# Stack of attention and feed-forward blocks over eight sequences

A Trainium2 kernel in Tile, and a series of changes to it. Each change is traced through the code, then its result is given.

The kernel keeps eight sequences resident in SBUF and runs nine layers over them, attention in items of one batch and one group of four heads, feed-forward in items of one batch. Each step of the last loop sorts units by key: `a` of the current item, `b` of the one before, `c` of the one two back, and `pre` of the next. TensorE writes scores, projections and transposes into three two-bank "sc" tiles and the single-bank "mm" and "o" tiles of PSUM, while ScalarE, VectorE and GpSimd evacuate, mask, exponentiate, normalise and add bias rows. Weights come by DMA on the sync queue into pools of one or two slots per tag, loaded during the layer before, the first layer's ahead of the loop. The framework derives the waits for data from reads and writes, gives a tile its slot at its first write, and keeps the first writes of one tag in code order.

## The inputs

The reference program's inputs, by name, type and shape:

~~~text
x: float32 [8, 512, 256]
ctx_1024: float32 [8, 512, 256]
L0_xattn_swq: float32 [256, 256]
L0_xattn_sbq: float32 [256]
L0_xattn_swk: float32 [256, 256]
L0_xattn_sbk: float32 [256]
L0_xattn_swv: float32 [256, 256]
L0_xattn_sbv: float32 [256]
L0_xattn_swo: float32 [256, 256]
L0_xattn_sbo: float32 [256]
L0_xattn_cwq: float32 [256, 256]
L0_xattn_cbq: float32 [256]
L0_xattn_cwk: float32 [256, 256]
L0_xattn_cbk: float32 [256]
L0_xattn_cwv: float32 [256, 256]
L0_xattn_cbv: float32 [256]
L0_xattn_cwo: float32 [256, 256]
L0_xattn_cbo: float32 [256]
L0_xattn_w1: float32 [256, 1024]
L0_xattn_b1: float32 [1024]
L0_xattn_w2: float32 [1024, 256]
L0_xattn_b2: float32 [256]
L0_xattn_g1: float32 [256]
L0_xattn_be1: float32 [256]
L0_xattn_g2: float32 [256]
L0_xattn_be2: float32 [256]
L0_xattn_g3: float32 [256]
L0_xattn_be3: float32 [256]
L1_xattn_sa_q_W: float32 [256, 256]
L1_xattn_sa_q_b: float32 [256]
L1_xattn_sa_k_W: float32 [256, 256]
L1_xattn_sa_k_b: float32 [256]
L1_xattn_sa_v_W: float32 [256, 256]
L1_xattn_sa_v_b: float32 [256]
L1_xattn_ca_q_W: float32 [256, 256]
L1_xattn_ca_q_b: float32 [256]
L1_xattn_ca_k_W: float32 [256, 256]
L1_xattn_ca_k_b: float32 [256]
L1_xattn_ca_v_W: float32 [256, 256]
L1_xattn_ca_v_b: float32 [256]
L1_xattn_m_Wq: float32 [16, 16, 256]
L1_xattn_m_bq: float32 [16, 16]
L1_xattn_m_Wk: float32 [16, 16, 256]
L1_xattn_m_bk: float32 [16, 16]
L1_xattn_m_Wv: float32 [16, 16, 256]
L1_xattn_m_bv: float32 [16, 16]
L1_xattn_m_Wo: float32 [256, 256]
L1_xattn_m_bo: float32 [256]
L1_xattn_c_Wq: float32 [16, 16, 256]
L1_xattn_c_bq: float32 [16, 16]
L1_xattn_c_Wk: float32 [16, 16, 256]
L1_xattn_c_bk: float32 [16, 16]
L1_xattn_c_Wv: float32 [16, 16, 256]
L1_xattn_c_bv: float32 [16, 16]
L1_xattn_c_Wo: float32 [256, 256]
L1_xattn_c_bo: float32 [256]
L1_xattn_ff_W1: float32 [1024, 256]
L1_xattn_ff_b1: float32 [1024]
L1_xattn_ff_W2: float32 [256, 1024]
L1_xattn_ff_b2: float32 [256]
L1_xattn_ln1_g: float32 [256]
L1_xattn_ln1_b: float32 [256]
L1_xattn_ln2_g: float32 [256]
L1_xattn_ln2_b: float32 [256]
L1_xattn_ln3_g: float32 [256]
L1_xattn_ln3_b: float32 [256]
L2_xattn_Wq: float32 [256, 256]
L2_xattn_Wkv: float32 [512, 256]
L2_xattn_Wo: float32 [256, 256]
L2_xattn_bo: float32 [256]
L2_xattn_ln_q_g: float32 [256]
L2_xattn_ln_q_b: float32 [256]
L2_xattn_ln_kv_g: float32 [256]
L2_xattn_ln_kv_b: float32 [256]
L2_xattn_W1: float32 [1024, 256]
L2_xattn_b1: float32 [1024]
L2_xattn_W2: float32 [256, 1024]
L2_xattn_b2: float32 [256]
L3_xattn_Wq: float32 [256, 256]
L3_xattn_bq: float32 [256]
L3_xattn_Wk: float32 [256, 256]
L3_xattn_bk: float32 [256]
L3_xattn_Wv: float32 [256, 256]
L3_xattn_bv: float32 [256]
L3_xattn_Wo: float32 [256, 256]
L3_xattn_bo: float32 [256]
L3_xattn_gamma: float32 [256]
L3_xattn_beta: float32 [256]
~~~

## The kernel

This version passes the check below.

~~~python
from contextlib import ExitStack
import numpy as np
import concourse.bass as bass
import concourse.tile as tile
from concourse import mybir
from concourse.masks import make_identity
from concourse._compat import with_exitstack
F32 = mybir.dt.float32
AF = mybir.ActivationFunctionType
ALU = mybir.AluOpType
AX = mybir.AxisListType
P = 128
NB = 8
S = 512
D = 256
H = 16
E = 16
G = 4
FF = 1024
WIN = 64
EPS = 1e-5
NEG = -1.0e30
NT = S // P
ND = D // P
NF = FF // P
@with_exitstack
def blocks_kernel(ctx: ExitStack, tc: tile.TileContext, t: dict, out: bass.AP):
    nc = tc.nc
    PSUM = bass.MemoryType.PSUM
    const = ctx.enter_context(tc.tile_pool(name="const", bufs=1))
    one = ctx.enter_context(tc.tile_pool(name="one", bufs=1))
    two = ctx.enter_context(tc.tile_pool(name="two", bufs=2))
    three = ctx.enter_context(tc.tile_pool(name="three", bufs=3))
    ps_sc = ctx.enter_context(tc.tile_pool(name="ps_sc", bufs=3, space=PSUM))
    ps_one = ctx.enter_context(tc.tile_pool(name="ps_one", bufs=1, space=PSUM))
    n_made = [0]
    def make(pool, shape, tag):
        n_made[0] += 1
        return pool.tile(shape, F32, tag=tag, name=f"{tag}_{n_made[0]}")
    def scores(name="sc"):
        return make(ps_sc, [P, 2, 512], "sc")
    x = [const.tile([P, NT, D], F32, tag=f"x{b}", name=f"x{b}") for b in range(NB)]
    ctxT = const.tile([P, NB, ND, S], F32, tag="ctxT", name="ctxT")
    for b in range(NB):
        nc.sync.dma_start(out=x[b], in_=t["x"][b].rearrange("(c p) d -> p c d", p=P))
    ident = const.tile([P, P], F32, tag="ident", name="ident")
    make_identity(nc, ident)
    eps = const.tile([P, 1], F32, tag="eps", name="eps")
    nc.gpsimd.memset(eps, EPS)
    def masked(tag, n, base, channel, step, base2=None):
        m = const.tile([P, n], F32, tag=tag, name=tag)
        nc.gpsimd.memset(m, 0.0)
        nc.gpsimd.affine_select(
            out=m, in_=m, pattern=[[step, n]], compare_op=ALU.is_ge, fill=NEG, base=base, channel_multiplier=channel
        )
        if base2 is not None:
            nc.gpsimd.affine_select(
                out=m, in_=m, pattern=[[-step, n]], compare_op=ALU.is_ge, fill=NEG, base=base2, channel_multiplier=-channel
            )
        return m
    maskA = {
        "causal": masked("mca", S, S - P, 1, -1),
        "window": masked("mwa", P + WIN, WIN, 1, -1, WIN - 1 - WIN),
    }
    maskB = {
        "causal": masked("mcb", P, 0, -1, 1),
        "window": masked("mwb", P + WIN, 0, -1, 1, WIN - 1),
    }
    pos = const.tile([P, S], F32, tag="pos", name="pos")
    nc.gpsimd.iota(pos, pattern=[[1, S]], base=-S // 2, channel_multiplier=0, allow_small_or_imprecise_dtypes=True)
    slopes = const.tile([P, 2 * G], F32, tag="slopes", name="slopes")
    nc.sync.dma_start(out=slopes, in_=t["slopes"])
    vaug, mpad = [], []
    for i in range(2):
        v = const.tile([P, NT, H, 32], F32, tag=f"vaug{i}", name=f"vaug{i}")
        nc.gpsimd.memset(v, 0.0)
        nc.gpsimd.memset(v[:, :, :, 0:1], 1.0)
        vaug.append(v)
        m = const.tile([P, NT, 4, 32], F32, tag=f"mpad{i}", name=f"mpad{i}")
        nc.gpsimd.memset(m, 0.0)
        mpad.append(m)
    def bc(row):
        return row.unsqueeze(1).to_broadcast([P, NT, D])
    def normalize(dst, src):
        st = make(two, [P, NT, 6], "st")
        mv = make(two, [P, NT, 2], "mv")
        for c in range(NT):
            nc.vector.bn_stats(out=st[:, c, :], in_=src[:, c, :])
            nc.vector.bn_aggr(out=mv[:, c, :], in_=st[:, c, :])
        sd = make(two, [P, NT], "sd")
        nc.scalar.activation(sd, mv[:, :, 1], AF.Sqrt, bias=eps)
        rs = make(two, [P, NT], "rs")
        nc.vector.reciprocal(rs, sd)
        for c in range(NT):
            nc.vector.tensor_scalar(
                dst[:, c, :], src[:, c, :], mv[:, c, 0:1], rs[:, c : c + 1], ALU.subtract, ALU.mult
            )
    def post_norm(b, g_row, b_row):
        normalize(x[b], x[b])
        nc.gpsimd.tensor_tensor(x[b], x[b], bc(g_row), ALU.mult)
        nc.gpsimd.tensor_tensor(x[b], x[b], bc(b_row), ALU.add)
    def transposed(dst, src, gain=None, shift=None):
        ps = scores()
        for d in range(ND):
            for c in range(NT):
                nc.tensor.transpose(ps[:, d, c * P : (c + 1) * P], src[:, c, d * P : (d + 1) * P], ident)
        if gain is None:
            nc.scalar.copy(dst, ps)
        else:
            for d in range(ND):
                nc.scalar.activation(
                    dst[:, d, :], ps[:, d, :], AF.Identity, bias=shift[:, d : d + 1], scale=gain[:, d : d + 1]
                )
    def token_major(lhsT, rhs, n):
        ps = scores().rearrange("p a (c d) -> p (a c) d", d=D)
        for c in range(NT):
            for k in range(n):
                nc.tensor.matmul(ps[:, c, :], lhsT(k, c), rhs(k), start=(k == 0), stop=(k == n - 1))
        return ps
    class Attention:
        def __init__(self, name, kind, kv, scale, norm_in=False, fold=False, bias_v=True, norm_out=True, last=False):
            self.name, self.kind, self.kv, self.scale = name, kind, kv, scale
            self.norm_in, self.fold, self.bias_v, self.norm_out, self.last = norm_in, fold, bias_v, norm_out, last
        def load(self):
            a = lambda k: t[f"{self.name}_{k}"]
            self.wq = make(two, [P, ND, G * P], "wq")
            self.wk = make(two, [P, ND, G * P], "wk")
            self.wv = make(two, [P, ND, D], "wv")
            self.wo = make(two, [P, ND, D], "wo")
            if not self.fold:
                nc.sync.dma_start(out=self.wq, in_=a("wq").rearrange("(c p) n -> p c n", p=P))
                nc.sync.dma_start(out=self.wk, in_=a("wk").rearrange("(c p) n -> p c n", p=P))
                nc.sync.dma_start(out=self.wv, in_=a("wv").rearrange("(c p) n -> p c n", p=P))
            nc.sync.dma_start(out=self.wo, in_=a("wo").rearrange("(c p) n -> p c n", p=P))
            n_rows, n_cols = a("rows").shape[0], a("cols").shape[1]
            self.rows = make(two, [P, 4, D], "rows")
            nc.sync.dma_start(out=self.rows[:, :n_rows, :], in_=a("rows").partition_broadcast(P))
            self.cols = make(two, [P, 16], "cols")
            nc.sync.dma_start(out=self.cols[:, :n_cols], in_=a("cols"))
        def prepare(self):
            if self.fold:
                self.fold_weights()
            else:
                nc.vector.tensor_scalar_mul(self.wq, self.wq, self.scale)
            nc.vector.tensor_scalar_mul(self.cols[:, 0:G], self.cols[:, 0:G], self.scale)
        def fold_weights(self):
            for i, (w, what) in enumerate(((self.wq, "q"), (self.wk, "k"), (self.wv, "v"))):
                n = D if what == "v" else G * P
                outer = make(two, [P, NT, D], "tmp")[:, 0:ND, :]
                nc.sync.dma_start(out=outer, in_=t[f"{self.name}_a{what}"].rearrange("(c p) n -> p c n", p=P))
                inner = make(two, [P, NT, D], "tmp").rearrange("p a d -> p (a d)")[:, 0 : ND * n]
                inner = inner.rearrange("p (c n) -> p c n", n=n)
                nc.sync.dma_start(out=inner, in_=t[f"{self.name}_m{what}"].rearrange("(c p) n -> p c n", p=P))
                own = self.cols[:, 2 * G + 2 * i : 2 * G + 2 * i + 2]
                ps = scores()
                for c in range(ND):
                    for k in range(ND):
                        nc.tensor.matmul(
                            ps[:, c, :n], outer[:, k, c * P : (c + 1) * P], inner[:, k, :], start=(k == 0), stop=(k == ND - 1)
                        )
                nc.scalar.activation(w, ps[:, :, :n], AF.Copy, scale=self.scale if what == "q" else 1.0)
                ps = make(ps_one, [P, 512], "mm")
                if what == "v":
                    spread = make(one, [P, ND, P], "spread")
                    for k in range(ND):
                        nc.vector.tensor_copy(spread[:, k, :], own[:, k : k + 1].to_broadcast([P, P]))
                    for k in range(ND):
                        nc.tensor.matmul(ps[:, :D], spread[:, k, :], inner[:, k, :], start=(k == 0), stop=(k == ND - 1))
                    nc.vector.tensor_tensor(self.rows[:, 0, :], ps[:, :D], self.rows[:, 0, :], ALU.add)
                else:
                    for g in range(G):
                        for k in range(ND):
                            nc.tensor.matmul(
                                ps[:, g : g + 1],
                                inner[:, k, g * P : (g + 1) * P],
                                own[:, k : k + 1],
                                start=(k == 0),
                                stop=(k == ND - 1),
                            )
                    cols = self.cols[:, i * G : (i + 1) * G]
                    nc.vector.tensor_tensor(cols, ps[:, :G], cols, ALU.add)
        def row(self, k):
            return self.rows[:, k if self.bias_v else k - 1, :]
        def pre(self, it):
            b, g = it.b, it.g
            units = []
            if g == 0:
                units.append(lambda: self.inputs_q(b))
                if self.kv == "ctx":
                    if self.name == "L0c":
                        units.append(lambda: self.inputs_ctx(b))
                elif self.kv == "norm":
                    units.append(lambda: self.inputs_norm(b))
                units.append(lambda: self.values(b))
            units.append(lambda: self.project(it))
            return units
        def inputs_q(self, b):
            self.xT = make(one, [P, ND, S], "xT")
            if self.norm_in:
                xn = make(two, [P, NT, D], "tmp")
                normalize(xn, x[b])
                transposed(self.xT, xn, self.cols[:, 8:10], self.cols[:, 10:12])
            else:
                transposed(self.xT, x[b])
            if self.kv == "x":
                self.kvT = self.xT
            elif self.kv == "ctx":
                self.kvT = ctxT[:, b]
            nc.gpsimd.tensor_tensor(x[b], x[b], bc(self.row(1)), ALU.add)
        def inputs_ctx(self, b):
            c = make(two, [P, NT, D], "tmp")
            nc.sync.dma_start(out=c, in_=t["ctx"][b].rearrange("(c p) d -> p c d", p=P))
            transposed(ctxT[:, b], c)
        def inputs_norm(self, b):
            c = make(two, [P, NT, D], "tmp")
            nc.sync.dma_start(out=c, in_=t["ctx"][b].rearrange("(c p) d -> p c d", p=P))
            normalize(c, c)
            self.kvT = make(one, [P, ND, S], "kvT")
            transposed(self.kvT, c, self.cols[:, 12:14], self.cols[:, 14:16])
        def values(self, b):
            kvT = self.kvT
            ps = token_major(lambda k, c: kvT[:, k, c * P : (c + 1) * P], lambda k: self.wv[:, k, :], ND)
            ps = ps.rearrange("p c (h e) -> p c h e", e=E)
            dst = vaug[b % 2][:, :, :, 1 : 1 + E]
            if self.bias_v:
                bv = self.rows[:, 0, :].rearrange("p (h e) -> p h e", e=E)
                for c in range(NT):
                    nc.vector.tensor_tensor(dst[:, c], ps[:, c], bv, ALU.add)
            else:
                for c in range(NT):
                    nc.vector.tensor_copy(dst[:, c], ps[:, c])
        def project(self, it):
            g = it.g
            it.v = vaug[it.b % 2]
            it.qT = make(three, [P, S], "qT")
            it.kT = make(three, [P, S], "kT")
            ps = scores()
            for i, (dst, w, src) in enumerate(((it.qT, self.wq, self.xT), (it.kT, self.wk, self.kvT))):
                for k in range(ND):
                    nc.tensor.matmul(
                        ps[:, i, :], w[:, k, g * P : (g + 1) * P], src[:, k, :], start=(k == 0), stop=(k == ND - 1)
                    )
                col = self.cols[:, i * G + g : i * G + g + 1]
                if self.kind == "window":
                    add = make(two, [P, NT, D], "tmp").rearrange("p a d -> p (a d)")[:, :S]
                    nc.gpsimd.tensor_scalar(add, pos, slopes[:, i * G + g : i * G + g + 1], col, ALU.mult, ALU.add)
                    nc.vector.tensor_tensor(dst, ps[:, i, :], add, ALU.add)
                else:
                    nc.scalar.activation(dst, ps[:, i, :], AF.Identity, bias=col)
        def a(self, it):
            it.m = mpad[it.n % 2]
            return [lambda c=c, p=p: self.maxima(it, c, p) for c in range(NT) for p in range(2)]
        def maxima(self, it, c, p):
            hi = S if self.kind == "full" else (c + 1) * P
            lo = max(0, c * P - WIN) if self.kind == "window" else 0
            n = hi - lo
            ps = scores()
            for j in range(2):
                r = 32 * (2 * p + j)
                nc.tensor.matmul(
                    ps[:, j, :n], it.qT[r : r + 32, c * P : (c + 1) * P], it.kT[r : r + 32, lo:hi], start=True, stop=True
                )
            if self.kind == "full":
                nc.vector.tensor_reduce(it.m[:, c, 2 * p : 2 * p + 2, 0], ps, AX.X, ALU.max)
                return
            mask = maskA[self.kind]
            width = mask.shape[1]
            for j in range(2):
                nc.vector.tensor_tensor_reduce(
                    out=ps[:, j, :n],
                    in0=ps[:, j, :n],
                    in1=mask[:, width - n : width],
                    scale=1.0,
                    scalar=-3.0e38,
                    op0=ALU.add,
                    op1=ALU.max,
                    accum_out=it.m[:, c, 2 * p + j, 0:1],
                )
        def b(self, it):
            units = [lambda: self.shift(it)]
            units += [lambda k=k, p=p: self.weigh(it, k, p) for k in range(NT) for p in range(2)]
            return units + [lambda: self.keep(it)]
        def shift(self, it):
            ps = make(ps_one, [P, 512], "mm")
            for c in range(NT):
                nc.tensor.transpose(ps[:, c * P : (c + 1) * P], it.m[:, c].rearrange("p h r -> p (h r)"), ident)
            nc.vector.tensor_tensor(it.qT, it.qT, ps, ALU.subtract)
            it.o = make(ps_one, [P, 512], "o")
        def weigh(self, it, k, p):
            lo = 0 if self.kind == "full" else k * P
            hi = min(S, lo + P + WIN) if self.kind == "window" else S
            n = hi - lo
            ps = scores()
            for j in range(2):
                r = 32 * (2 * p + j)
                nc.tensor.matmul(
                    ps[:, j, :n], it.kT[r : r + 32, k * P : (k + 1) * P], it.qT[r : r + 32, lo:hi], start=True, stop=True
                )
            if self.kind != "full":
                mask = maskB[self.kind]
                w = min(n, mask.shape[1])
                nc.vector.tensor_tensor(
                    ps[:, :, :w], ps[:, :, :w], mask[:, :w].unsqueeze(1).to_broadcast([P, 2, w]), ALU.add
                )
            e = make(two, [P, 2, S], "exp")
            nc.scalar.activation(e[:, :, :n], ps[:, :, :n], AF.Exp)
            for j in range(2):
                r = 32 * (2 * p + j)
                nc.tensor.matmul(
                    it.o[r : r + 32, lo:hi],
                    it.v[:, k, 4 * it.g + 2 * p + j, :],
                    e[:, j, :n],
                    start=(k == 0),
                    stop=(k == NT - 1),
                    skip_group_check=(self.kind == "window"),
                )
        def keep(self, it):
            it.oT = make(two, [P, S], "oT")
            nc.scalar.copy(it.oT, it.o)
        def c(self, it):
            units = [lambda: self.divide(it)]
            if it.g == G - 1:
                units += [lambda: self.outputs(it), lambda: self.residual(it), lambda: self.finish(it)]
            return units
        def divide(self, it):
            if it.g == 0:
                self.o = make(one, [P, NT, D], "otok")
            ps = make(ps_one, [P, 512], "mm")
            for c in range(NT):
                nc.tensor.transpose(ps[:, c * P : (c + 1) * P], it.oT[:, c * P : (c + 1) * P], ident)
            ps = ps.rearrange("p (c h r) -> p c h r", c=NT, r=32)
            inv = make(two, [P, NT, 4, 1], "inv")
            nc.vector.reciprocal(inv, ps[:, :, :, 0:1])
            dst = self.o.rearrange("p c (g h e) -> p g c h e", g=G, e=E)[:, it.g]
            nc.vector.tensor_tensor(dst, ps[:, :, :, 1 : 1 + E], inv.to_broadcast([P, NT, 4, E]), ALU.mult)
        def outputs(self, it):
            self.oT = make(one, [P, ND, S], "onT")
            transposed(self.oT, self.o)
        def residual(self, it):
            oT = self.oT
            ps = token_major(lambda k, c: oT[:, k, c * P : (c + 1) * P], lambda k: self.wo[:, k, :], ND)
            nc.vector.tensor_tensor(x[it.b], ps, x[it.b], ALU.add)
        def finish(self, it):
            if self.norm_out:
                post_norm(it.b, self.row(2), self.row(3))
            if self.last:
                nc.sync.dma_start(out=out[it.b].rearrange("(c p) d -> p c d", p=P), in_=x[it.b])
        def items(self):
            return [(b, g) for b in range(NB) for g in range(G)]
    class FeedForward:
        def __init__(self, name, func, norm_out=True):
            self.name, self.func, self.norm_out = name, func, norm_out
        def load(self):
            a = lambda k: t[f"{self.name}_{k}"]
            self.w1 = make(one, [P, ND, FF], "w1")
            self.w2 = make(one, [P, NF, D], "w2")
            nc.sync.dma_start(out=self.w1, in_=a("w1").rearrange("(c p) n -> p c n", p=P))
            nc.sync.dma_start(out=self.w2, in_=a("w2").rearrange("(c p) n -> p c n", p=P))
            n_rows = a("rows").shape[0]
            self.rows = make(two, [P, 4, D], "rows")
            nc.sync.dma_start(out=self.rows[:, :n_rows, :], in_=a("rows").partition_broadcast(P))
            self.cols = make(two, [P, 16], "cols")
            nc.sync.dma_start(out=self.cols[:, :NF], in_=a("cols"))
        def prepare(self):
            pass
        def pre(self, it):
            return [lambda: self.inputs(it)]
        def inputs(self, it):
            it.xT = make(one, [P, ND, S], "xT")
            transposed(it.xT, x[it.b])
            nc.gpsimd.tensor_tensor(x[it.b], x[it.b], bc(self.rows[:, 0, :]), ALU.add)
        def a(self, it):
            def first():
                it.hT = make(one, [P, NF, S], "hT")
            return [first] + [lambda f=f: self.up(it, f) for f in range(NF // 2)] + [lambda: self.down(it)]
        def up(self, it, f):
            ps = scores()
            for j in range(2):
                n = 2 * f + j
                for k in range(ND):
                    nc.tensor.matmul(
                        ps[:, j, :], self.w1[:, k, n * P : (n + 1) * P], it.xT[:, k, :], start=(k == 0), stop=(k == ND - 1)
                    )
                nc.scalar.activation(it.hT[:, n, :], ps[:, j, :], self.func, bias=self.cols[:, n : n + 1])
        def down(self, it):
            ps = token_major(lambda k, c: it.hT[:, k, c * P : (c + 1) * P], lambda k: self.w2[:, k, :], NF)
            nc.vector.tensor_tensor(x[it.b], ps, x[it.b], ALU.add)
        def b(self, it):
            return []
        def c(self, it):
            return [lambda: post_norm(it.b, self.rows[:, 1, :], self.rows[:, 2, :])] if self.norm_out else []
        def items(self):
            return [(b, 0) for b in range(NB)]
    class Item:
        pass
    layers = [
        Attention("L0s", "window", "x", E**-0.5),
        Attention("L0c", "full", "ctx", E**-0.5),
        FeedForward("L0f", AF.Gelu),
        Attention("L1s", "causal", "x", D**-0.5, fold=True),
        Attention("L1c", "full", "ctx", D**-0.5, fold=True),
        FeedForward("L1f", AF.Gelu),
        Attention("L2c", "full", "norm", E**-0.5, norm_in=True, bias_v=False, norm_out=False),
        FeedForward("L2f", AF.Silu, norm_out=False),
        Attention("L3c", "full", "ctx", E**-0.5, last=True),
    ]
    todo = []
    for i, layer in enumerate(layers):
        for n, (b, g) in enumerate(layer.items()):
            it = Item()
            it.b, it.g, it.n, it.layer, it.first = b, g, len(todo), layer, n == 0
            it.next = layers[i + 1] if n == 3 and i + 1 < len(layers) else None
            todo.append(it)
    layers[0].load()
    for step in range(-1, len(todo) + 2):
        units = []
        def at(i):
            return todo[i] if 0 <= i < len(todo) else None
        begin = 2.2
        if (it := at(step)) is not None:
            if isinstance(it.layer, FeedForward):
                begin = 4.5
            if it.next is not None:
                units.append((-1.0, it.next.load))
            units += [(1.0 * k, u) for k, u in enumerate(it.layer.a(it))]
        if (it := at(step - 1)) is not None:
            units += [(1.5 + k, u) for k, u in enumerate(it.layer.b(it))]
        if (it := at(step - 2)) is not None:
            units += [(0.7 + 2 * k, u) for k, u in enumerate(it.layer.c(it))]
        if (it := at(step + 1)) is not None:
            if it.first:
                units.append((begin - 0.2, it.layer.prepare))
            units += [(begin + 1.5 * k, u) for k, u in enumerate(it.layer.pre(it))]
        for _, u in sorted(units, key=lambda w: w[0]):
            u()
def _strips(w):
    o = np.zeros((w.shape[0], H, 32), np.float32)
    o[:, :, 1 : 1 + E] = w.reshape(w.shape[0], H, E)
    return o.reshape(w.shape[0], H * 32)
def _columns(v, first=0.0, r17=None, r18=None):
    o = np.zeros((H, 32), np.float32)
    if v is not None:
        o[:, 1 : 1 + E] = v.reshape(H, E)
    o[:, 0] = first
    if r17 is not None:
        o[:, 17] = r17
    if r18 is not None:
        o[:, 18] = r18
    return o.reshape(G, P).T
def _chunks(v):
    return v.reshape(-1, P).T
def _layout(i):
    a = {"x": i["x"], "ctx": i["ctx_1024"]}
    slopes = np.exp2(-8.0 * np.arange(1, H + 1) / H).astype(np.float32)
    zero = np.zeros(H, np.float32)
    a["slopes"] = np.concatenate([_columns(None, r18=np.ones(H, np.float32)), _columns(None, r17=slopes)], axis=1)
    def attention(name, wq, bq, wk, bk, wv, bv, wo, rows, more=()):
        a[f"{name}_wq"], a[f"{name}_wk"], a[f"{name}_wv"], a[f"{name}_wo"] = _strips(wq), _strips(wk), wv, wo
        window = name == "L0s"
        q = _columns(bq, r17=4.0) if window else _columns(bq)
        k = _columns(bk, 1.0, r18=-slopes) if window else _columns(bk, 1.0)
        a[f"{name}_cols"] = np.concatenate([q, k, *more], axis=1)
        a[f"{name}_rows"] = np.stack(([] if bv is None else [bv]) + list(rows))
    p = lambda k: i[f"L0_xattn_{k}"]
    for name, s, n in (("L0s", "s", "1"), ("L0c", "c", "2")):
        attention(
            name, p(s + "wq"), p(s + "bq"), p(s + "wk"), p(s + "bk"), p(s + "wv"), p(s + "bv"), p(s + "wo"),
            [p(s + "bo"), p("g" + n), p("be" + n)],
        )
    a["L0f_w1"], a["L0f_w2"], a["L0f_cols"] = p("w1"), p("w2"), _chunks(p("b1"))
    a["L0f_rows"] = np.stack([p("b2"), p("g3"), p("be3")])
    p = lambda k: i[f"L1_xattn_{k}"]
    for name, s, m, n in (("L1s", "sa_", "m_", "1"), ("L1c", "ca_", "c_", "2")):
        for w in "qkv":
            inner = p(f"{m}W{w}").reshape(D, D).T
            a[f"{name}_a{w}"] = p(f"{s}{w}_W")
            a[f"{name}_m{w}"] = inner if w == "v" else _strips(inner)
        a[f"{name}_wo"] = p(m + "Wo").T
        a[f"{name}_cols"] = np.concatenate(
            [_columns(p(m + "bq")), _columns(p(m + "bk"), 1.0)] + [_chunks(p(f"{s}{w}_b")) for w in "qkv"], axis=1
        )
        a[f"{name}_rows"] = np.stack([p(m + "bv").reshape(D), p(m + "bo"), p(f"ln{n}_g"), p(f"ln{n}_b")])
    a["L1f_w1"], a["L1f_w2"], a["L1f_cols"] = p("ff_W1").T, p("ff_W2").T, _chunks(p("ff_b1"))
    a["L1f_rows"] = np.stack([p("ff_b2"), p("ln3_g"), p("ln3_b")])
    p = lambda k: i[f"L2_xattn_{k}"]
    attention(
        "L2c", p("Wq").T, None, p("Wkv")[:D].T, None, p("Wkv")[D:].T, None, p("Wo").T, [p("bo")],
        [_chunks(p(k)) for k in ("ln_q_g", "ln_q_b", "ln_kv_g", "ln_kv_b")],
    )
    a["L2f_w1"], a["L2f_w2"], a["L2f_cols"] = p("W1").T, p("W2").T, _chunks(p("b1"))
    a["L2f_rows"] = np.stack([p("b2")])
    p = lambda k: i[f"L3_xattn_{k}"]
    attention(
        "L3c", p("Wq"), p("bq"), p("Wk"), p("bk"), p("Wv"), p("bv"), p("Wo"), [p("bo"), p("gamma"), p("beta")]
    )
    return {k: np.ascontiguousarray(v) for k, v in a.items()}
def kernel(**inputs):
    import concourse.bacc as bacc
    from concourse.bass_utils import run_bass_kernel_spmd
    arrays = _layout({k: np.asarray(v) for k, v in inputs.items()})
    nc = bacc.Bacc("TRN2", target_bir_lowering=False, num_devices=1)
    aps = {
        k: nc.dram_tensor(f"in_{k}", v.shape, mybir.dt.from_np(v.dtype), kind="ExternalInput").ap()
        for k, v in arrays.items()
    }
    out = nc.dram_tensor("out", (NB, S, D), F32, kind="ExternalOutput").ap()
    with tile.TileContext(nc) as tc:
        blocks_kernel(tc, aps, out)
    r = run_bass_kernel_spmd(nc, [{f"in_{k}": v for k, v in arrays.items()}], core_ids=[0])
    return r.results[0]["out"]
~~~

## The check

Each version is built for the chip and then run in the instruction-level simulator with its race detector on. The run must end, and the outputs must be finite and agree with the reference within bounds. A version can fail by a data race (a PSUM bank conflict among them), a semaphore race, a deadlock, NaN or inf, wrong values, a read of memory that it has not written, or a refusal by the build. The simulator fills memory that was never written with NaN and refuses most reads of bytes that still belong to an earlier tile. Tile gives a tile its slot at its first write; tiles of one tag take their slots in the order in which the code first writes them, while other ready work may be reordered; a deadlock over slots is found when the kernel is built.

## Change 1, to the kernel above

~~~diff
--- before.py
+++ after.py
@@ -37,7 +37,7 @@
     def make(pool, shape, tag):
         n_made[0] += 1
         return pool.tile(shape, F32, tag=tag, name=f"{tag}_{n_made[0]}")
-    def scores(name="sc"):
+    def scores():
         return make(ps_sc, [P, 2, 512], "sc")
     x = [const.tile([P, NT, D], F32, tag=f"x{b}", name=f"x{b}") for b in range(NB)]
     ctxT = const.tile([P, NB, ND, S], F32, tag="ctxT", name="ctxT")
@@ -278,7 +278,7 @@
                 )
         def b(self, it):
             units = [lambda: self.shift(it)]
-            units += [lambda k=k, p=p: self.weigh(it, k, p) for k in range(NT) for p in range(2)]
+            units += [lambda k=k, p=p: self.weigh(it, k, p) for k in range(NT) for p in (1, 0)]
             return units + [lambda: self.keep(it)]
         def shift(self, it):
             ps = make(ps_one, [P, 512], "mm")
@@ -286,6 +286,7 @@
                 nc.tensor.transpose(ps[:, c * P : (c + 1) * P], it.m[:, c].rearrange("p h r -> p (h r)"), ident)
             nc.vector.tensor_tensor(it.qT, it.qT, ps, ALU.subtract)
             it.o = make(ps_one, [P, 512], "o")
+            it.ready = None
         def weigh(self, it, k, p):
             lo = 0 if self.kind == "full" else k * P
             hi = min(S, lo + P + WIN) if self.kind == "window" else S
@@ -304,17 +305,24 @@
                 )
             e = make(two, [P, 2, S], "exp")
             nc.scalar.activation(e[:, :, :n], ps[:, :, :n], AF.Exp)
+            self.apply(it)
+            it.ready = (e, k, p, lo, hi)
+        def apply(self, it):
+            if it.ready is None:
+                return
+            e, k, p, lo, hi = it.ready
             for j in range(2):
                 r = 32 * (2 * p + j)
                 nc.tensor.matmul(
                     it.o[r : r + 32, lo:hi],
                     it.v[:, k, 4 * it.g + 2 * p + j, :],
-                    e[:, j, :n],
+                    e[:, j, : hi - lo],
                     start=(k == 0),
                     stop=(k == NT - 1),
                     skip_group_check=(self.kind == "window"),
                 )
         def keep(self, it):
+            self.apply(it)
             it.oT = make(two, [P, S], "oT")
             nc.scalar.copy(it.oT, it.o)
         def c(self, it):
~~~

The change holds each exp tile back in `it.ready` so that its matmuls into `it.o` are issued by the next `weigh` or by `keep`, visits p as 1 then 0, and drops an unused argument of `scores`. Two things are to be checked: whether the two "exp" slots suffice for a tile consumed one call late, and whether every quadrant of `it.o` receives each k once, in order, before `keep` copies it.

`weigh` first writes its tile at `nc.scalar.activation(e[:, :, :n], ps[:, :, :n], AF.Exp)` and then calls `self.apply(it)`, which issues the two matmuls of the tuple stored by the preceding call. The reads of tile n-2 are therefore written in call n-1, ahead of the `Exp` of call n that takes its slot. At that `Exp` only tile n-1 is still unread, so two tiles are live, which is the `bufs` of `two`. `keep` consumes the eighth tile in the same step.

The order is (k, p) = (0,1), (0,0), and so on to (3,1), (3,0). The first `apply` returns on the `None` set by `shift`, calls two to eight issue tuples one to seven, and `keep` issues the eighth before `nc.scalar.copy(it.oT, it.o)`. Each quadrant gets four matmuls, k from 0 to 3. The Trainium skill (PSUM — Partial Sum Buffer) limits the clearing of a starting matmul to its own bank and quadrant, so swapping p disturbs no other sum. The stored `hi - lo` equals that unit's `n`.

Verdict: it passes the check.

Result: the version passed the check.

## Change 2, on top of change 1

~~~diff
--- before.py
+++ after.py
@@ -316,7 +316,7 @@
                 nc.tensor.matmul(
                     it.o[r : r + 32, lo:hi],
                     it.v[:, k, 4 * it.g + 2 * p + j, :],
-                    e[:, j, : hi - lo],
+                    e[:, j, :n],
                     start=(k == 0),
                     stop=(k == NT - 1),
                     skip_group_check=(self.kind == "window"),
~~~

The change has `apply` slice the exp tile with `n` in place of `hi - lo`. Two things are to be checked: whether the `n` visible inside `apply` equals the width of `it.o[r : r + 32, lo:hi]` for the stored unit, and whether the columns of `e` that the matmul reads are exactly those that the `Exp` activation wrote.

`apply` unpacks `e, k, p, lo, hi = it.ready`, takes only `it`, and assigns no `n`. The `n = hi - lo` of `weigh` is local to `weigh`. The name therefore resolves to the enclosing `blocks_kernel`, where `for n, (b, g) in enumerate(layer.items()):` was the last to bind it. That loop has finished with all nine layers before any unit runs. The last layer, `L3c`, has 8 × 4 = 32 items, so `n` is 31 in every call of `apply`.

The first tuple is stored by the first item of `L0s` with k = 0, p = 1, `lo` = 0 and `hi` = min(512, 0 + 128 + 64) = 192. The second `weigh` calls `apply` on it. `Exp` wrote columns 0 to 191 of `e`, and the matmul names columns 0 to 30, so nothing unwritten is read, but 161 written columns are left out.

The output is `it.o[64:96, 0:192]`, 192 columns wide, against a moving operand of 31. A matmul gives one output column per moving column, so the build rejects this first call.

Verdict: the build refuses it.

Result: the version was refused by the build.

~~~text
AssertionError: matmul output free dimension mismatch: expected 31 (rhs free dimension), but got 192
  line 443, in blocks_kernel: u()
  line 281, in <lambda>: units += [lambda k=k, p=p: self.weigh(it, k, p) for k in range(NT) for p in (1, 0)]
  line 308, in weigh: self.apply(it)
  line 316, in apply: nc.tensor.matmul(
~~~

## Change 3, to the kernel above

This one passes the check and is taken as given; a later change starts from it.

~~~diff
--- before.py
+++ after.py
@@ -409,7 +409,7 @@
         for n, (b, g) in enumerate(layer.items()):
             it = Item()
             it.b, it.g, it.n, it.layer, it.first = b, g, len(todo), layer, n == 0
-            it.next = layers[i + 1] if n == 3 and i + 1 < len(layers) else None
+            it.next = layers[i + 1] if n == 0 and i + 1 < len(layers) else None
             todo.append(it)
     layers[0].load()
     for step in range(-1, len(todo) + 2):
~~~

## Change 4, on top of change 3

~~~diff
--- before.py
+++ after.py
@@ -429,8 +429,8 @@
             units += [(0.7 + 2 * k, u) for k, u in enumerate(it.layer.c(it))]
         if (it := at(step + 1)) is not None:
             if it.first:
-                units.append((begin - 0.2, it.layer.prepare))
-            units += [(begin + 1.5 * k, u) for k, u in enumerate(it.layer.pre(it))]
+                units.append((2.0, it.layer.prepare))
+            units += [(2.2 + 1.5 * k, u) for k, u in enumerate(it.layer.pre(it))]
         for _, u in sorted(units, key=lambda w: w[0]):
             u()
 def _strips(w):
~~~

The change places `prepare` at 2.0 and the `pre` units from 2.2 at every step, so during `FeedForward` items they come before the later `up` units. Two things are to be checked: whether the single "xT" slot can be released by the `up` calls written after the next `xT`, and whether the "sc" first-write order lets those `up` calls run when L1s's `values` is written among them.

`it.xT` of a `FeedForward` item is read by `up` f = 0 to 3 at keys 1.0, 2.0, 3.0 and 4.0, and the next item's `inputs` now sits at 2.2. Between two feed-forward items this closes well: the transposes fill one "sc" tile, which waits for "xT", while the ups at 3.0 and 4.0 rotate through the other two slots, read the old `xT`, not the new one, and release it.

At `L0f`'s last item the next item is `L1s`, with `kv` "x" and `self.kvT = self.xT`. Its `inputs_q` is at 2.2 and its `values` at 3.7. The "sc" first-write order is then `inputs_q`, `up` f = 2, `values`, `up` f = 3.

The copy into the new `xT` waits for the one "xT" slot, held by `L0f`'s last `xT`. That slot needs the reads of `up` f = 3. Its "sc" tile must be first written after that of `values`, although a slot is free. The first matmul of `values` reads the new `xT`, whose copy is the one waiting. The circle is closed, and the build finds a deadlock.

Verdict: it deadlocks.

Result: the version deadlocked.

~~~text
DeadlockException: Deadlock detected!
Tile w1_3543_14771 (needed by I-14773, InstDMACopy from kernel.py::357) is waiting for a slot of tag 'w1' of pool 'one' (bufs=1); all of that tag's slots are held by w1_1167_4905.
Tile w2_3544_14772 (needed by I-14774, InstDMACopy from kernel.py::358) is waiting for a slot of tag 'w2' of pool 'one' (bufs=1); all of that tag's slots are held by w2_1168_4906.
Tile cols_2439_10105 (needed by I-10106, InstDMACopy from kernel.py::139) is waiting for a slot of tag 'cols' of pool 'two' (bufs=2); all of that tag's slots are held by cols_1170_4911, cols_2298_9174.
Tile wo_4658_18952 (needed by I-18956, InstDMACopy from kernel.py::134) is waiting for a slot of tag 'wo' of pool 'two' (bufs=2); all of that tag's slots are held by wo_2296_9170, wo_2437_10101.
[cut]
~~~

## Change 5, to the kernel above

~~~diff
--- before.py
+++ after.py
@@ -429,8 +429,8 @@
             units += [(0.7 + 2 * k, u) for k, u in enumerate(it.layer.c(it))]
         if (it := at(step + 1)) is not None:
             if it.first:
-                units.append((begin - 0.2, it.layer.prepare))
-            units += [(begin + 1.5 * k, u) for k, u in enumerate(it.layer.pre(it))]
+                units.append((2.0, it.layer.prepare))
+            units += [(2.2 + 1.5 * k, u) for k, u in enumerate(it.layer.pre(it))]
         for _, u in sorted(units, key=lambda w: w[0]):
             u()
 def _strips(w):
~~~

The change replaces the `begin` offset with fixed positions, 2.0 for `prepare` and 2.2 onward for `pre`, which moves these units earlier while a `FeedForward` item runs. Two things are to be checked: whether each "sc" tile written before the last `up` can get its first write without needing the new `xT`, and whether the old "xT" is released once all its `up` reads are done.

In `L0f`'s last step the units with "sc" tiles between `up` f = 1 and `down` are the three folds of `prepare` at 2.0, `inputs_q` of `L1s` at 2.2, `up` f = 2 at 3.0, `values` at 3.7 and `up` f = 3 at 4.0. The folds read fetched weights, `inputs_q` transposes `x[0]`, and `up` f = 2 reads the old `it.xT`, so all of these can make their first write. `values` cannot: `L1s` has `kv` "x", so `self.kvT = self.xT`, and the first matmul of `token_major` reads the new `xT`.

The old "xT" has sixteen matmul reads, four in each `up`. Twelve can run. The last four belong to `up` f = 3, whose "sc" tile comes after that of `values` in code order. With `inputs_q` holding one of three slots and `up` f = 2 drained by `self.func`, slots are free, but the order bars their use.

So `up` f = 3 waits for `values`, `values` for the copy into the new `xT`, that copy for the single "xT" slot, and the slot for `up` f = 3. None of the four can move, which is a deadlock at build time.

Verdict: it deadlocks.

Result: the version deadlocked.

~~~text
DeadlockException: Deadlock detected!
Tile w1_3647_15163 (needed by I-15165, InstDMACopy from kernel.py::357) is waiting for a slot of tag 'w1' of pool 'one' (bufs=1); all of that tag's slots are held by w1_1271_5297.
Tile w2_3648_15164 (needed by I-15166, InstDMACopy from kernel.py::358) is waiting for a slot of tag 'w2' of pool 'one' (bufs=1); all of that tag's slots are held by w2_1272_5298.
Tile cols_2521_10447 (needed by I-10448, InstDMACopy from kernel.py::139) is waiting for a slot of tag 'cols' of pool 'two' (bufs=2); all of that tag's slots are held by cols_1274_5303, cols_2356_9541.
Tile wo_4716_19319 (needed by I-19323, InstDMACopy from kernel.py::134) is waiting for a slot of tag 'wo' of pool 'two' (bufs=2); all of that tag's slots are held by wo_2354_9537, wo_2519_10443.
[cut]
~~~
